# A change to a kernel

A Trainium2 kernel in raw Bass. Each change is traced through the code before it is run; then its result is given, and at the end why.

## The inputs

From the reference program:

~~~python
kernel_name = 'mk_gnn_ffn_d1_gnn_r8_6d8924'
_drawn_inputs = setup_inputs
def setup_inputs(seed: int=0):
    np.random.seed(seed)
    _w = jnp.asarray
    def _rec_inputs():
        import jax
        import jax.numpy as jnp
        _gk = jax.random.key(seed)
        x = -0.0003713 + 1 * jax.random.normal(jax.random.fold_in(_gk, 1), (6250, 256), jnp.float32)
        src = jax.random.randint(jax.random.fold_in(_gk, 2), (200000,), 0, 6250, jnp.int32)
        dst = jax.random.randint(jax.random.fold_in(_gk, 3), (200000,), 0, 6250, jnp.int32)
        _o = jnp.argsort(dst, stable=True)
        src = src[_o]
        dst = dst[_o]
        edge_type_8 = jax.random.randint(jax.random.fold_in(_gk, 12), (200000,), 0, 8, jnp.int32)
        return (x, src, dst, edge_type_8)
    x, src, dst, edge_type_8 = _rec_inputs()
    def _L0_gnn_setup():
        import jax, jax.numpy as jnp
        import numpy as np
        N, E, D, R, L = (6250, 31250, 256, 8, 3)
        key = jax.random.key(seed)
        k = jax.random.split(key, 7)
        scale = 1.0 / np.sqrt(D)
        x = jax.random.normal(k[0], (N, D), dtype=jnp.float32)
        edge_index = jax.random.randint(k[1], (2, E), 0, N, dtype=jnp.int64)
        edge_type = jax.random.randint(k[2], (E,), 0, R, dtype=jnp.int64)
        W_rel = jax.random.normal(k[3], (L, R, D, D), dtype=jnp.float32) * scale
        W_root = jax.random.normal(k[4], (L, D, D), dtype=jnp.float32) * scale
        bias = jax.random.normal(k[5], (L, D), dtype=jnp.float32) * 0.02
        return {'x': x, 'edge_index': edge_index, 'edge_type': edge_type, 'W_rel': W_rel, 'W_root': W_root, 'bias': bias}
    _L0_gnn_all = _L0_gnn_setup()
    _L0_gnn_in = {k: v for k, v in _L0_gnn_all.items() if k in ('W_rel', 'W_root', 'bias')}
    del _L0_gnn_all
    def _L0_ffn_setup():
        import jax, jax.numpy as jnp
        import numpy as np
        EPS = 1e-08
        key = jax.random.key(seed)
        kx, kw, kb = jax.random.split(key, 3)
        B, S, K, N = (64, 512, 256, 256)
        x = jax.random.normal(kx, (B, S, K), dtype=jnp.float32)
        bound_w = np.sqrt(6.0 / K) / np.sqrt(1.0 + 5.0)
        weight = jax.random.uniform(kw, (N, K), dtype=jnp.float32, minval=-bound_w, maxval=bound_w)
        bound_b = 1.0 / np.sqrt(K)
        bias = jax.random.uniform(kb, (N,), dtype=jnp.float32, minval=-bound_b, maxval=bound_b)
        return {'x': x, 'weight': weight, 'bias': bias}
    _L0_ffn_all = _L0_ffn_setup()
    _L0_ffn_in = {k: v for k, v in _L0_ffn_all.items() if k in ('weight', 'bias')}
    del _L0_ffn_all
    return {'x': x, 'src': src, 'dst': dst, 'edge_type_8': edge_type_8, 'L0_gnn_W_rel': _L0_gnn_in['W_rel'], 'L0_gnn_W_root': _L0_gnn_in['W_root'], 'L0_gnn_bias': _L0_gnn_in['bias'], 'L0_ffn_weight': _L0_ffn_in['weight'], 'L0_ffn_bias': _L0_ffn_in['bias']}
def setup_inputs(seed=0):
    import zlib
    import numpy as np
    out = dict(_drawn_inputs(seed))
    spreads = {}
    factors = {'L0_gnn_bias': 8.0, 'L0_ffn_bias': 200.0}
    for name, (base, spread) in spreads.items():
        noise = np.random.default_rng([zlib.crc32(name.encode()), seed]).standard_normal(out[name].shape)
        drawn = base * np.exp(spread * noise) if base else spread * noise
        out[name] = jnp.asarray(drawn.astype(out[name].dtype))
    for name, factor in factors.items():
        out[name] = (out[name] * factor).astype(out[name].dtype)
    return out
~~~

## The kernel

This version passes the check below. Parts that the changes do not touch are left out, as marked.

~~~python
from contextlib import ExitStack
import concourse.bass as bass
from concourse import mybir
N, D, E, R, L = 6250, 256, 200000, 8, 3
P = 128
KH = D // P
TILES = -(-N // P)
LAST_ROWS = N - (TILES - 1) * P
NP_ = TILES * P
CH = 3
TE = CH * P
TPG = 9
GROUPS = -(-E // (TE * TPG))
TRIPLES = GROUPS * TPG
CHUNKS = TRIPLES * CH
WIN = 16
SLOTS = P + WIN
BLOCKS = -(-TRIPLES // P)
FULL_BLOCKS = TRIPLES // P
LAST_TRIPLES = TRIPLES - FULL_BLOCKS * P
FULL_TRIPLES = E // TE
TAIL = E - FULL_TRIPLES * TE
BATCH = 3
BATCHES = TPG // BATCH
AHEAD = TPG
NO_TYPE = 1 << 17
META = 13
XC = 6
XCHUNKS = 8
FETCHED = GROUPS // 2 - 1
HALF = P // 2
LOADS = 32
LN_EPS = 1e-5
LOG_EPS = 1e-8
assert TRIPLES == FULL_TRIPLES + 2 and 0 < TAIL < TE and BLOCKS == FULL_BLOCKS + 1 and TILES == XC * XCHUNKS + 1
assert WIN * R == P and GROUPS > TILES and GROUPS == 2 * FETCHED + 2
def gnn_ffn(nc, x, src, dst, etype, w_rel, w_root, gnn_bias, ffn_w, ffn_b, out):
    fp32, bf16 = mybir.dt.float32, mybir.dt.bfloat16
    i32, u32 = mybir.dt.int32, mybir.dt.uint32
    ALU = mybir.AluOpType
    ACT = mybir.ActivationFunctionType
    AX = mybir.AxisListType.X
    DVE, PE, SCALAR = mybir.EngineType.DVE, mybir.EngineType.PE, mybir.EngineType.Activation
    SP = mybir.EngineType.SP
    ds = bass.ds
    tables = [nc.dram_tensor(f"node_table{i}", [NP_, D], fp32, kind="Internal").ap() for i in range(2)]
    span_dram = nc.dram_tensor("triple_span", [2, BLOCKS * P], fp32, kind="Internal").ap()
    meta_dram = nc.dram_tensor("group_meta", [GROUPS, META], i32, kind="Internal").ap()
    place_dram = nc.dram_tensor("group_place", [GROUPS, 3], fp32, kind="Internal").ap()
    end_dram = nc.dram_tensor("tile_end", [TILES, 1], i32, kind="Internal").ap()
    ctx = ExitStack()
    with ctx:
        def sb(name, shape, dt):
            return ctx.enter_context(nc.sbuf_tensor(name, shape, dt))
        def at(name, shape, dt, base, offset=0):
            return nc.alloc_sbuf_tensor_at(name, shape, dt, offset=base + offset)
        def sem(name):
            return ctx.enter_context(nc.semaphore(name))
        rows = sb("rows", [P, TPG * CH * D], fp32)
        acc_at = nc.sbuf_base + (-nc.sbuf_base) % 32
        acc = sb("acc", [P, TILES + 1, D], fp32)
        wrel_at = nc.sbuf_base + (-nc.sbuf_base) % 32
        wrel = sb("wrel", [P, KH, R * D], fp32)
        x_in = at("x_in", [P, TILES, D], fp32, acc_at)
        edge_bytes = BLOCKS * TE * 4
        edges_at = nc.sbuf_base + (-nc.sbuf_base) % 32
        dst_raw = sb("dst_raw", [P, BLOCKS, TE], i32)
        code_f = sb("code_f", [P, BLOCKS, TE], fp32)
        far_idx = at("far_idx", [1, FETCHED * P], i32, edges_at)
        assert FETCHED * P * 4 <= 2 * edge_bytes
        src_raw = at("src_raw", [P, BLOCKS, TE], i32, wrel_at)
        type_raw = at("type_raw", [P, BLOCKS, TE], i32, wrel_at, edge_bytes)
        assert 2 * edge_bytes <= KH * R * D * 4
        src_f = src_raw[:, :, :].bitcast(fp32)
        key_f = dst_raw[:, :, :].bitcast(fp32)
        wroot = sb("wroot", [P, L, KH, D], fp32)
        bias_bc = sb("bias_bc", [P, L, D], fp32)
        fbias_bc = sb("fbias_bc", [P, D], fp32)
# ... lines 79 to 93 left out
        own_place = sb("own_place", [P, 1], fp32)
        iota_i = sb("iota_i", [P, TILES * R], i32)
        meta_row = sb("meta_row", [1, GROUPS * META], i32)
        end_row = sb("end_row", [1, TILES + 1], i32)
        x_tile = sb("x_tile", [P, D], fp32)
        xT = sb("xT", [P, KH, P], fp32)
# ... lines 100 to 126 left out
        span9 = sb("span9", [GROUPS, 2, TPG], fp32)
        g_f = sb("g_f", [GROUPS, 6], fp32)
        g_range = sb("g_range", [GROUPS, TPG], fp32)
        g_place = sb("g_place", [GROUPS, 3], fp32)
        g_int = sb("g_int", [GROUPS, 2], i32)
        g_meta = sb("g_meta", [GROUPS, META], i32)
        by_tile = sb("by_tile", [TILES, GROUPS], fp32)
        tile_f = sb("tile_f", [TILES, 3], fp32)
        tile_i = sb("tile_i", [TILES, 1], i32)
        w_raw = sb("w_raw", [P, KH, D], fp32)
        w_sgn = sb("w_sgn", [P, KH, D], bf16)
        diag = sb("diag", [P, KH, P], fp32)
        ones = sb("ones", [P, P], fp32)
        banks = [ctx.enter_context(nc.psum_tensor(f"bank{i}", [P, 512], fp32)) for i in range(8)]
        seg = [banks[i][:, 0:D].rearrange("p (h n) -> p h n", h=KH) for i in range(3)]
        out_ps = banks[3][:, 0:D]
        place_ps = banks[4][:, 0:P]
        extra_ps = banks[5][:, 0:D].rearrange("p (h n) -> p h n", h=KH)
        extra_out = banks[5][:, D:2 * D]
        lns_ps, lns_sign_ps = banks[5][:, 0:D], banks[5][:, D:2 * D]
        xT_ps = banks[6][:, 0:D].rearrange("p (h n) -> p h n", h=KH)
        root_ps = banks[6][:, D:2 * D]
# ... lines 149 to 192 left out
        root_loaded = sem("root_loaded")
        biases_loaded = sem("biases_loaded")
        ffn_loaded = sem("ffn_loaded")
        w_ready = sem("w_ready")
        w_transposed = sem("w_transposed")
        w_taken = sem("w_taken")
        far_idx_loaded = sem("far_idx_loaded")
        far_fetched = [[sem(f"far_fetched{l}_{h}") for h in range(2)] for l in range(L)]
        far_copied = sem("far_copied")
        gathered = [sem(f"gathered{k}") for k in range(TPG)]
        onehot_ready = sem("onehot_ready")
        seg_ready = sem("seg_ready")
        agg_added = sem("agg_added")
        agg_ready = sem("agg_ready")
        agg_zeroed = sem("agg_zeroed")
        x_tile_loaded = sem("x_tile_loaded")
        xT_ps_ready = sem("xT_ps_ready")
        xT_ready = sem("xT_ready")
        root_ready = sem("root_ready")
# ... lines 212 to 226 left out
        fin_ready = sem("fin_ready")
        dve_mark, act_mark = sem("dve_mark"), sem("act_mark")
        sp_mark, pe_mark = sem("sp_mark"), sem("pe_mark")
        x_res_loaded = sem("x_res_loaded")
        x1_ready = sem("x1_ready")
# ... lines 232 to 244 left out
        FULL_EDGES = FULL_BLOCKS * P * TE
        REST = FULL_TRIPLES - FULL_BLOCKS * P
        block = ctx.enter_context(nc.Block())
        @block.sync
        def _(sp):
            def load_weights(l):
                for h in range(KH):
                    sp.dma_start(wrel[:, h, :].rearrange("p (r e) -> p r e", r=R),
                                 w_rel[ds(l, 1), :, h * P:(h + 1) * P, :].rearrange("o r p e -> (o p) r e")).then_inc(rel_loaded, 16)
            for c, (lo, hi) in enumerate(x_chunks):
                end = min(hi, TILES - 1)
# ... lines 256 to 259 left out
            for to, of in ((dst_raw, dst), (type_raw, etype)):
                sp.dma_start(to[:, 0:FULL_BLOCKS, :], of[0:FULL_EDGES].rearrange("(b p e) -> p b e", p=P, e=TE)).then_inc(edges_loaded, 16)
                sp.dma_start(to[0:REST, FULL_BLOCKS, :], of[FULL_EDGES:FULL_TRIPLES * TE].rearrange("(p e) -> p e", e=TE)).then_inc(edges_loaded, 16)
                sp.dma_start(to[REST:REST + 1, FULL_BLOCKS, 0:TAIL], of[FULL_TRIPLES * TE:E].unsqueeze(0)).then_inc(edges_loaded, 16)
            sp.dma_start(dst_raw[REST:REST + 1, FULL_BLOCKS, TAIL:TE], dst[E - (TE - TAIL):E].unsqueeze(0)).then_inc(edges_loaded, 16)
            sp.dma_start(dst_raw[REST + 1:REST + 2, FULL_BLOCKS, :], dst[E - TE:E].unsqueeze(0)).then_inc(edges_loaded, 16)
            sp.dma_start(w_raw[:, :, :], ffn_w.rearrange("(h p) k -> p h k", p=P)).then_inc(ffn_loaded, 16)
            sp.dma_start(bias_bc[:, :, :], gnn_bias.unsqueeze(0).to_broadcast([P, L, D])).then_inc(biases_loaded, 16)
            sp.dma_start(fbias_bc[:, :], ffn_b.unsqueeze(0).to_broadcast([P, D])).then_inc(biases_loaded, 16)
            for c, (lo, hi) in enumerate(x_chunks):
                sp.wait_ge(xn_ready, hi)
                sp.dma_start(tables[0][lo * P:hi * P, :].rearrange("(t p) d -> p t d", p=P), x_in[:, lo:hi, :]).then_inc(first_stored, 16)
            sp.wait_ge(span_taken, 1)
            sp.dma_start(span_dram.rearrange("m (b p) -> (m b) p", p=P), span_rows[:, :]).then_inc(span_stored, 16)
            sp.wait_ge(span_stored, 16)
            for m in range(2):
                sp.dma_start(span9[:, m, :], span_dram[m, 0:TRIPLES].rearrange("(g k) -> g k", k=TPG)).then_inc(span_loaded, 16)
            sp.wait_ge(turned, 11)
            load_weights(0)
            full_groups = src[0:(GROUPS - 2) * TPG * TE].rearrange("(g e) -> g e", e=TPG * TE)
            sp.dma_start(far_idx[:, :].rearrange("o (g e) -> o g e", e=P),
                         full_groups[1::2, TPG * TE - P:TPG * TE].unsqueeze(0)).then_inc(far_idx_loaded, 16)
            for l in range(L):
                sp.dma_start(wroot[:, l, :, :], w_root[ds(l, 1), :, :].rearrange("o (h p) e -> (o p) h e", p=P)).then_inc(root_loaded, 16)
            sp.wait_ge(meta_ready, 1)
            sp.dma_start(meta_dram, g_meta[:, :]).then_inc(meta_stored, 16)
            sp.dma_start(place_dram, g_place[:, :]).then_inc(meta_stored, 16)
            sp.wait_ge(meta_stored, 16 * 2)
            sp.dma_start(meta_row[:, :], meta_dram.rearrange("g m -> (g m)").unsqueeze(0)).then_inc(meta_loaded, 16)
            sp.dma_start(place_bc[:, :, :], place_dram.unsqueeze(0).to_broadcast([P, GROUPS, 3])).then_inc(place_loaded, 16)
            sp.wait_ge(ends_ready, 1)
            sp.dma_start(end_dram, tile_i[:, :]).then_inc(ends_stored, 16)
            sp.wait_ge(ends_stored, 16)
            sp.dma_start(end_row[0:1, 1:TILES + 1], end_dram.rearrange("t o -> (t o)").unsqueeze(0)).then_inc(ends_loaded, 16)
            sp.wait_ge(first_stored, 16 * XCHUNKS)
            def fetch(layer):
                sp.wait_ge(far_idx_loaded, 16)
                with sp.Fori(0, FETCHED) as i:
                    sp.wait_ge(far_copied, i * 2 + (layer * 2 * FETCHED + 2))
                    sp.sem_inc(sp_mark, 1)
                    for q in range(P // LOADS):
                        _, nodes = nc.values_load_multi_w_load_instructions(
                            far_idx[0:1, ds(i * P + q * LOADS, LOADS)], engines=[SP], min_val=0, max_val=N - 1,
                            skip_runtime_bounds_check_because="sources are nodes")
                        for m in range(LOADS):
                            p = q * LOADS + m
                            sp.dma_start(far_rows[p:p + 1, :].rearrange("o (a b) -> o a b", a=2),
                                         tables[layer % 2][ds(nodes[m], 1), :].rearrange("o (a b) -> o a b", a=2)
                                         ).then_inc(far_fetched[layer][p // HALF], 16)
            fetch(0)
            for layer in range(L - 1):
                sp.wait_ge(out_ready, (layer + 1) * GROUPS + 1)
                sp.wait_ge(stored, 16 * TILES * (layer + 1) + 16)
                load_weights(layer + 1)
                fetch(layer + 1)
            sp.wait_ge(out_stored, 16 * TILES + 16)
        @block.gpsimd
        def _(pool):
            count = [0]
            def step(ins):
                count[0] += 1
                ins.then_inc(setup, 1)
                pool.wait_ge(setup, count[0])
            def iota_to(to, of, pattern, base, by_partition):
                step(pool.iota(of, pattern=pattern, base=base, channel_multiplier=by_partition))
                step(pool.tensor_copy(to, of))
            pool.memset(src_raw[:, FULL_BLOCKS, :], 0).then_inc(src_padded, 1)
            pool.memset(dst_raw[:, FULL_BLOCKS, :], 0).then_inc(edges_padded, 1)
            pool.memset(type_raw[:, FULL_BLOCKS, :], NO_TYPE).then_inc(edges_padded, 1)
            step(pool.memset(ident[:, :], 1.0))
            step(pool.affine_select(ident[:, :], ident[:, :], pattern=[[1, P]], compare_op=ALU.is_equal,
                                    fill=0.0, base=0, channel_multiplier=-1))
            pool.tensor_copy(ident_bf[:, :], ident[:, :]).then_inc(ident_ready, 1)
            pool.wait_ge(src_loaded, 16 * 5)
            pool.tensor_copy(src_f, src_raw[:, :, :]).then_inc(src_ready, 1)
            iota_to(tile_code[:, :], iota_i[:, :], [[P * R, TILES], [1, R]], 0, 0)
            iota_to(node_code[:, :], iota_i[:, 0:P], [[R, P]], 0, 0)
            iota_to(own_place[:, :], iota_i[:, 0:1], [[0, 1]], 0, 1)
            iota_to(tile_f[:, 0:1], iota_i[0:TILES, 0:1], [[0, 1]], P, P)
            iota_to(tile_f[:, 1:2], iota_i[0:TILES, 0:1], [[0, 1]], 1, 1)
            iota_to(g_f[:, 0:1], iota_i[0:GROUPS, 0:1], [[0, 1]], 0, 1)
            iota_to(by_tile[:, :], iota_i[0:TILES, 0:GROUPS], [[1, GROUPS]], 1, 0)
            step(pool.iota(iota_i[:, 0:P], pattern=[[1, P]], base=0, channel_multiplier=0))
            pool.sem_inc(iota_ready, 1)
            pool.wait_ge(idx_ready, 1)
            for layer in range(L):
                if layer == 0:
                    pool.wait_ge(first_stored, 16 * XCHUNKS)
                else:
                    pool.wait_ge(stored, 16 * TILES * layer + 16)
                for g in range(GROUPS):
                    for k in range(TPG if g < GROUPS - 1 else TPG - 1):
                        n = layer * TRIPLES + g * TPG + k
                        if n >= TPG:
                            pool.wait_ge(seg_ready, n - TPG + 1)
                        for j in range(CH - 1 if g % 2 and k == TPG - 1 else CH):
                            s = (k * CH + j) * D
                            pool.indirect_dma_start(
                                rows[:, s:s + D], None, tables[layer % 2],
                                bass.IndirectOffsetOnAxis(ap=idx[:, g * TPG + k, j:j + 1], axis=0),
                            ).then_inc(gathered[k], 16)
        @block.tensor
        def _(pe):
            pe.sem_inc(xT_ps_ready, 1)
            pe.sem_inc(out_ready, 1)
            extras = pe.alloc_register("pe_extras")
            pe.reg_mov(extras, 0)
            owed = pe.alloc_register("pe_owed")
            pe.reg_mov(owed, 0)
            def products(to, of, hot, k=0, hot_k=0):
                for h in range(KH):
                    for j in range(CH):
                        s = (k * CH + j) * D + h * P
                        last = nc.tensor.matmul(to[:, h, :], of[:, s:s + P], hot[:, hot_k * CH + j, :], start=(j == 0), stop=(j == CH - 1))
                return last
            def last_rows(layer, g):
                k = TPG - 1
                before = layer * 16 * ((GROUPS - 1) * CH - FETCHED)
                copied = layer * 2 * FETCHED
                with pe.If(g % 2 > 0):
                    pe.wait_ge(gathered[k], g * (16 * CH - 8) + (before + 16 * CH - 8))
                    pe.wait_ge(far_copied, g + (copied + 3))
                    pe.sem_inc(pe_mark, 1)
                with pe.Else():
                    pe.wait_ge(gathered[k], g * (16 * CH - 8) + (before + 16 * CH))
                    pe.sem_inc(pe_mark, 1)
            def rows_of(layer, g, k):
                gg = g + layer * GROUPS
                if k < TPG - 1:
                    pe.wait_ge(gathered[k], gg * (16 * CH) + 16 * CH)
                else:
                    with pe.If(g < GROUPS - 1):
                        last_rows(layer, g)
                        pe.sem_inc(pe_mark, 1)
            def extra_products(layer, g, more):
                with pe.If(more > 0):
                    transform(layer, g + layer * GROUPS)
                    pe.reg_mov(owed, 0)
# ... lines 398 to 401 left out
                    with pe.Fori(0, more):
                        with pe.Fori(0, TPG):
                            with pe.Fori(0, R) as r:
                                done = pe.snap(extras, min_val=0, max_val=1 << 20)
                                pe.wait_ge(onehot_x_ready, done + 1)
                                pe.sem_inc(pe_mark, 1)
                                products(extra_ps, rows_x, onehot_x).then_inc(seg_x_ready, 1)
                                pe.wait_ge(sums_x_ready, done + 1)
                                pe.sem_inc(pe_mark, 1)
                                for h in range(KH):
                                    last = nc.tensor.matmul(extra_out, sums_x[:, h, :], wrel[:, h, ds(r * D, D)],
                                                            start=(h == 0), stop=(h == KH - 1))
                                last.then_inc(out_x_ready, 1)
                                pe.reg_add(extras, extras, 1)
                    pe.sem_inc(pe_mark, 1)
            def turn(gg):
                pe.wait_ge(x_tile_loaded, gg * 16 + 16)
                pe.wait_ge(root_used, gg + 1)
                pe.sem_inc(pe_mark, 1)
                for h in range(KH):
                    last = nc.tensor.transpose(xT_ps[:, h, :], x_tile[:, h * P:(h + 1) * P], ident[:, :])
                last.then_inc(xT_ps_ready, 1)
# ... lines 424 to 429 left out
                    def multiply(half):
                        for r in range(R):
                            for h in range(KH):
                                last = nc.tensor.matmul(out_ps, agg[:, half * KH + h, r, 0:P], wrel[:, h, r * D:(r + 1) * D],
                                                        start=(r == 0 and h == 0), stop=(r == R - 1 and h == KH - 1))
                        last.then_inc(out_ready, 1)
# ... lines 436 to 443 left out
            def group(layer, g, late=None):
                gg = g + layer * GROUPS
                _, (more,) = nc.values_load_multi_w_load_instructions(
                    meta_row[0:1, ds(g * META + (TPG + 2), 1)], engines=[PE], min_val=0, max_val=TILES,
                    skip_runtime_bounds_check_because="a count of tiles")
                extra_products(layer, g, more)
                for k in range(TPG):
                    n = g * TPG + (layer * TRIPLES + k)
                    if k % BATCH == 0:
                        pe.wait_ge(onehot_ready, gg * BATCHES + (k // BATCH + 1))
                    if k == TPG - 1:
                        with pe.If(g < GROUPS - 1):
                            last_rows(layer, g)
                            pe.wait_ge(agg_added, n + 1)
                            pe.sem_inc(pe_mark, 1)
                            products(seg[k % 3], rows, onehot[:, k // BATCH, :, :], k, k % BATCH).then_inc(seg_ready, 1)
                        with pe.Else():
                            pe.wait_ge(agg_added, n + 3)
                            pe.sem_inc(seg_ready, 1)
                        pe.sem_inc(pe_mark, 1)
                        continue
                    rows_of(layer, g, k)
                    pe.wait_ge(agg_added, n + 1)
                    pe.sem_inc(pe_mark, 1)
                    products(seg[k % 3], rows, onehot[:, k // BATCH, :, :], k, k % BATCH).then_inc(seg_ready, 1)
                    if k == 1:
                        transform(layer, gg)
                        pe.reg_mov(owed, 1)
                    if late and k == BATCH:
                        with pe.If(g < late[0]):
                            turn_ended(layer, late[1])
                    if late and k == BATCH + 2:
                        with pe.If(g < late[0]):
                            multiply_ended(layer, late[1])
                    if layer == 0 and k == BATCH:
                        turn(gg)
                    if layer == 0 and k == BATCH + 2:
                        pe.wait_ge(root_loaded, 16 * L)
                        pe.wait_ge(xT_ready, gg + 1)
                        pe.sem_inc(pe_mark, 1)
                        for h in range(KH):
                            last = nc.tensor.matmul(root_ps, xT[:, h, :], wroot[:, 0, h, :], start=(h == 0), stop=(h == KH - 1))
                        last.then_inc(root_ready, 1)
            pe.wait_ge(ident_ready, 1)
            def turn_edges(of, first_bank):
                for j in range(CH):
                    for b in range(FULL_BLOCKS):
                        last = nc.tensor.transpose(banks[first_bank + j][:, b * P:(b + 1) * P], of[:, b, j * P:(j + 1) * P], ident[:, :])
                    last.then_inc(turned, 1)
            def turn_last(of, bank, first):
                for j in range(CH):
                    c = first + j * LAST_TRIPLES
                    last = nc.tensor.transpose(banks[bank][:, c:c + LAST_TRIPLES], of[0:LAST_TRIPLES, FULL_BLOCKS, j * P:(j + 1) * P],
                                               ident[0:LAST_TRIPLES, 0:LAST_TRIPLES])
                return last
# ... lines 499 to 580 left out
        def _(act):
            def sums_of(t):
                return acc[:, ds(t, 1), :].rearrange("p o d -> p (o d)")
            act.sem_inc(stored, 16)
            act.sem_inc(out_stored, 16)
            act.wait_ge(src_padded, 1)
            act.dma_start(src_raw[:, 0:FULL_BLOCKS, :], src[0:FULL_EDGES].rearrange("(b p e) -> p b e", p=P, e=TE)).then_inc(src_loaded, 16)
            act.dma_start(src_raw[0:REST, FULL_BLOCKS, :], src[FULL_EDGES:FULL_TRIPLES * TE].rearrange("(p e) -> p e", e=TE)).then_inc(src_loaded, 16)
            act.dma_start(src_raw[REST:REST + 1, FULL_BLOCKS, 0:TAIL], src[FULL_TRIPLES * TE:E].unsqueeze(0)).then_inc(src_loaded, 16)
            act.dma_start(src_raw[REST:REST + 1, FULL_BLOCKS, TAIL:TE], src[E - (TE - TAIL):E].unsqueeze(0)).then_inc(src_loaded, 16)
            act.dma_start(src_raw[REST + 1:REST + 2, FULL_BLOCKS, :], src[E - TE:E].unsqueeze(0)).then_inc(src_loaded, 16)
            for c, (lo, hi) in enumerate(x_chunks):
                act.wait_ge(var_ready, c + 1)
# ... lines 594 to 610 left out
            act.wait_ge(biases_loaded, 32)
            act.wait_ge(first_stored, 16 * XCHUNKS)
            nc.scalar.copy(acc[:, :, :], bias_bc[:, 0:1, :].to_broadcast([P, TILES + 1, D])).then_inc(acc_set, 1)
            act.wait_ge(w_transposed, 1)
            for m in range(KH):
                nc.scalar.copy(wT[:, :, m * P:(m + 1) * P], banks[m][:, 0:D].rearrange("p (h n) -> p h n", h=KH))
                nc.scalar.copy(wsT[:, :, m * P:(m + 1) * P],
                               banks[2 + m][:, :].bitcast(bf16)[:, 0:D].rearrange("p (h n) -> p h n", h=KH))
            nc.scalar.copy(wmax_bc[:, :], banks[7][:, 0:D]).then_inc(w_taken, 1)
            act.wait_ge(meta_loaded, 16)
            act.wait_ge(ends_loaded, 16)
            act.dma_start(x_tile[:, :], tables[0][0:P, :]).then_inc(x_tile_loaded, 16)
            def group(layer, g, late=None):
                gg = g + layer * GROUPS
                act.wait_ge(out_ready, gg + 1)
                act.sem_inc(act_mark, 1)
                nc.scalar.copy(agg[:, ds((g + 1) % 2 * KH, KH), :, :].rearrange("p h r s -> p (h r s)"),
                               zero_col[:, :].to_broadcast([P, KH * R * SLOTS])).then_inc(agg_zeroed, 1)
                if late:
                    with act.If(g < late[0]):
                        ended(layer, late[1])
                if layer == 0:
                    act.wait_ge(xT_ps_ready, gg + 2)
                    act.sem_inc(act_mark, 1)
                    nc.scalar.copy(xT[:, :, :], xT_ps).then_inc(xT_ready, 1)
                    tile = act.value_load(meta_row[0:1, ds(g * META + (TPG + 3), 1)], min_val=0, max_val=TILES - 1)
                    act.dma_start(x_tile[:, :], tables[0][ds(tile * P, P), :]).then_inc(x_tile_loaded, 16)
                if late and layer < L - 1:
                    with act.If(g < late[0]):
                        next_sums(layer, late[1])
            def next_sums(layer, t):
                done = t + layer * TILES
                act.wait_ge(next_ready, done + 1)
                act.sem_inc(act_mark, 1)
                nc.scalar.copy(sums_of(t), next_ps).then_inc(acc_set, 1)
            def ended(layer, t, last=False):
                if layer < L - 1:
                    done = t + layer * TILES
                    act.wait_ge(nextT_ps_ready, done + 1)
                    act.sem_inc(act_mark, 1)
                    nc.scalar.copy(nextT[:, :, :], nextT_ps).then_inc(nextT_ready, 1)
                    return
                act.wait_ge(var_ready, t + (XCHUNKS + 1))
                act.sem_inc(act_mark, 1)
                nc.scalar.activation(moments[:, TILES, 1:2], moments[:, TILES, 1:2], ACT.Sqrt, bias=eps_col[:, :]).then_inc(std_ready, 1)
                if not last:
                    with act.If(t < TILES - 2):
                        row = nc.s_assert_within(t * P + P, P, (TILES - 2) * P, skip_runtime_bounds_check_because="the branch is taken where a full tile follows")
                        act.dma_start(xres[:, :], x[ds(row, P), :]).then_inc(x_res_loaded, 16)
                    with act.Else():
                        act.dma_start(xres[0:LAST_ROWS, :], x[(TILES - 1) * P:N, :]).then_inc(x_res_loaded, 16)
                act.wait_ge(z_ready, t + 1)
                act.sem_inc(act_mark, 1)
                nc.scalar.activation(sgn[:, :], z[:, :], ACT.Sign).then_inc(sgn_ready, 1)
                act.wait_ge(mag_transposed, t + 1)
                act.sem_inc(act_mark, 1)
                nc.scalar.copy(magT[:, :, :], mag_ps).then_inc(magT_ready, 1)
                nc.scalar.copy(sgnT[:, :, :], sgn_ps).then_inc(sgnT_ready, 1)
                act.wait_ge(lns_ready, t + 1)
                act.sem_inc(act_mark, 1)
                nc.scalar.activation(osgn[:, :], lns_sign_ps, ACT.Sign).then_inc(osgn_ready, 1)
                act.wait_ge(out_done, t + 2)
                act.sem_inc(act_mark, 1)
                if last:
                    act.dma_start(out[(TILES - 1) * P:N, :], res[0:LAST_ROWS, :]).then_inc(out_stored, 16)
                else:
                    row = nc.s_assert_within(t * P, 0, (TILES - 2) * P, skip_runtime_bounds_check_because="the last tile comes behind the loop")
                    act.dma_start(out[ds(row, P), :], res[:, :]).then_inc(out_stored, 16)
            def finish_sums(layer, t, end):
                done = t + layer * TILES
                act.wait_ge(group_done, end + (layer * GROUPS + 2))
                act.wait_ge(stored, done * 16 + 16)
                act.sem_inc(act_mark, 1)
                nc.scalar.activation(new_x[:, :], sums_of(t), ACT.Relu).then_inc(fin_ready, 1)
                act.wait_ge(fin_ready, done + 1)
                act.sem_inc(act_mark, 1)
                act.dma_start(tables[(layer + 1) % 2][ds(t * P, P), :], new_x[:, :]).then_inc(stored, 16)
            for layer in range(L):
                if layer == L - 1:
# ... lines 690 to 695 left out
                with act.Fori(1, TILES) as t:
                    _, (start, end) = nc.values_load_multi_w_load_instructions(
                        end_row[0:1, ds(t, 2)], engines=[SCALAR], min_val=0, max_val=GROUPS)
                    with act.If(end > start):
                        with act.Fori(start, end) as g:
                            group(layer, g, (start + 1, t - 1))
                    with act.Else():
                        ended(layer, t - 1)
                        if layer < L - 1:
                            next_sums(layer, t - 1)
                    if layer < L - 1:
                        finish_sums(layer, t, end)
                    act.sem_inc(act_mark, 1)
                ended(layer, TILES - 1, last=True)
                if layer < L - 1:
# ... lines 711 to 714 left out
        def _(dve):
            def sums_of(t):
                return acc[:, ds(t, 1), :].rearrange("p o d -> p (o d)")
            steps = [0]
            def chained(ins):
                steps[0] += 1
                ins.then_inc(prep_step, 1)
                dve.wait_ge(prep_step, steps[0])
            nc.vector.memset(x_in[:, TILES - 1, :], 0.0).then_inc(x_padded, 1)
            nc.vector.memset(eps_col[:, :], LN_EPS)
            nc.vector.memset(zero_col[:, :], 0.0)
            nc.vector.memset(one_row[:, :], 1.0)
            nc.vector.memset(end_row[0:1, 0:1], 0)
            dve.sem_inc(agg_added, 3)
            dve.sem_inc(root_used, 1)
            dve.sem_inc(out_done, 1)
            dve.sem_inc(group_done, 2)
            dve.sem_inc(agg_ready, 1)
            dve.sem_inc(far_copied, 2)
            def statistics(c):
                lo, hi = x_chunks[c]
                dve.wait_ge(x_loaded[c], 32 if c == XCHUNKS - 1 else 16)
                for t in range(lo, hi):
                    last = nc.vector.bn_stats(stats[:, t - lo, :], x_in[:, t, :])
                last.then_inc(stats_ready, 1)
                dve.wait_ge(stats_ready, c + 1)
                for t in range(lo, hi):
                    last = nc.vector.bn_aggr(moments[:, t, :], stats[:, t - lo, :])
                last.then_inc(var_ready, 1)
            def scales(c):
                lo, hi = x_chunks[c]
                dve.wait_ge(std_ready, c + 1)
                nc.vector.reciprocal(moments[:, lo:hi, 1:2], moments[:, lo:hi, 1:2]).then_inc(inv_ready, 1)
                dve.wait_ge(inv_ready, c + 1)
                nc.vector.scalar_tensor_tensor(shift[:, lo:hi, :], moments[:, lo:hi, 0:1], -1.0, moments[:, lo:hi, 1:2],
                                               ALU.mult, ALU.mult).then_inc(shift_ready, 1)
# ... lines 751 to 766 left out
            dve.wait_ge(code_ready, 1)
            chained(nc.vector.scalar_tensor_tensor(key_f, type_raw[:, :, :], float(WIN), dst_raw[:, :, :], ALU.mult, ALU.add))
            for b in range(BLOCKS):
                last = nc.vector.tensor_scalar(key_f[:, b, :], key_f[:, b, :], span[:, 0, b:b + 1], None, ALU.subtract)
# ... lines 771 to 813 left out
            def make_onehots(g, b):
                return nc.vector.tensor_tensor(
                    onehot[:, b, :, :], place_ps.unsqueeze(1).to_broadcast([P, BATCH * CH, P]),
                    key[:, ds(g * TPG + b * BATCH, BATCH), :].rearrange("p t c -> p (t c)").unsqueeze(2).to_broadcast([P, BATCH * CH, P]),
                    ALU.is_equal)
# ... lines 819 to 832 left out
            dve.wait_ge(ends_loaded, 16)
            def held(g):
                if not isinstance(g, int):
                    dve.sem_inc(dve_mark, 1)
            def extra_tiles(layer, g, first, more):
                gg = g + layer * GROUPS
                with dve.If(more > 0):
                    groups = dve.snap(spread, min_val=0, max_val=1 << 20)
                    dve.wait_ge(rows_landed, groups + 1)
                    dve.wait_ge(group_done, gg + 2)
                    dve.sem_inc(dve_mark, 1)
                    with dve.Fori(0, more) as i:
                        tile = nc.s_assert_within(first + i, 0, TILES - 1, skip_runtime_bounds_check_because="the group's greatest destination lies in the last of these tiles")
                        with dve.Fori(0, TPG * R) as q:
                            k, r = q // R, q % R
                            done = dve.snap(extras, min_val=0, max_val=1 << 20)
                            nc.vector.tensor_copy(rows_x[:, :], rows[:, ds(k * (CH * D), CH * D)]).then_inc(rows_x_ready, 1)
                            nc.vector.tensor_scalar(code_x[:, :], code[:, ds(k + g * TPG, 1), :].rearrange("p o c -> p (o c)"),
                                                    tile_code[:, ds(tile * R + r, 1)], None, ALU.subtract).then_inc(code_x_ready, 1)
                            dve.wait_ge(code_x_ready, done + 1)
                            dve.wait_ge(rows_x_ready, done + 1)
                            dve.sem_inc(dve_mark, 1)
                            nc.vector.tensor_tensor(onehot_x[:, :, :], node_code[:, :].unsqueeze(1).to_broadcast([P, CH, P]),
                                                    code_x[:, :].unsqueeze(2).to_broadcast([P, CH, P]), ALU.is_equal).then_inc(onehot_x_ready, 1)
                            dve.wait_ge(seg_x_ready, done + 1)
                            dve.sem_inc(dve_mark, 1)
                            nc.vector.tensor_copy(sums_x[:, :, :], extra_ps).then_inc(sums_x_ready, 1)
                            dve.wait_ge(out_x_ready, done + 1)
                            dve.sem_inc(dve_mark, 1)
                            nc.vector.tensor_tensor(sums_of(tile), extra_out, sums_of(tile), ALU.add).then_inc(acc_x_added, 1)
                            dve.wait_ge(acc_x_added, done + 1)
                            dve.sem_inc(dve_mark, 1)
                            dve.reg_add(extras, extras, 1)
                    dve.reg_add(spread, spread, 1)
                    dve.sem_inc(dve_mark, 1)
            def take_fetched(layer, g):
                for h in range(2):
                    dve.wait_ge(far_fetched[layer][h], g * (8 * HALF) + 8 * HALF)
                held(g)
                s = (TPG * CH - 1) * D
                nc.vector.tensor_copy(rows[:, s:s + D], far_rows[:, :]).then_inc(far_copied, 2)
            def group(layer, g, late=None):
                gg = g + layer * GROUPS
                if layer < L - 1 and g % 2 and g < GROUPS - 1:
                    take_fetched(layer, g)
                if layer == L - 1:
                    with dve.If(g < GROUPS - 1):
                        with dve.If(g % 2 > 0):
                            take_fetched(layer, g)
                        dve.sem_inc(dve_mark, 1)
                _, places = nc.values_load_multi_w_load_instructions(
                    meta_row[0:1, ds(g * META, TPG)], engines=[DVE], min_val=0, max_val=P - 1,
                    skip_runtime_bounds_check_because="each was masked to a place in a tile")
                _, (root, first, more) = nc.values_load_multi_w_load_instructions(
                    meta_row[0:1, ds(g * META + TPG, 3)], engines=[DVE], min_val=0, max_val=TILES,
                    skip_runtime_bounds_check_because="a tile or the place behind the last one, a tile, and a count of tiles")
                first = nc.s_assert_within(first, 0, TILES - 1, skip_runtime_bounds_check_because="the tile of a node")
                extra_tiles(layer, g, first, more)
                half = ds(g % 2 * KH, KH)
                last_group = layer < L - 1 and g == GROUPS - 1
                dve.wait_ge(agg_zeroed, gg + 1)
                held(g)
                for k in range(TPG):
                    n = g * TPG + (layer * TRIPLES + k)
                    def add():
                        dve.wait_ge(seg_ready, n + 1)
                        dve.wait_ge(agg_added, n + 3)
                        held(g)
                        window = agg[:, half, :, ds(places[k], WIN)]
                        nc.vector.tensor_tensor(window, seg[k % 3].rearrange("p h (r w) -> p h r w", r=R), window, ALU.add).then_inc(agg_added, 1)
                    def no_edge():
                        dve.wait_ge(agg_added, n + 3)
                        dve.sem_inc(agg_added, 1)
                    if k < TPG - 1:
                        add()
                    elif layer < L - 1:
                        (add if g < GROUPS - 1 else no_edge)()
                    else:
                        with dve.If(g < GROUPS - 1):
                            add()
                        with dve.Else():
                            no_edge()
                        dve.sem_inc(dve_mark, 1)
                    if k % BATCH == BATCH - 1 and not (k == TPG - 1 and last_group):
                        make_onehots(g + 1, k // BATCH).then_inc(onehot_ready, 1)
# ... lines 918 to 926 left out
                held(g)
                nc.vector.tensor_tensor(agg[:, half, :, 0:WIN], agg[:, half, :, 0:WIN], agg[:, half, :, P:SLOTS], ALU.add).then_inc(agg_ready, 1)
                if last_group:
                    make_onehots(g + 1, BATCHES - 1).then_inc(onehot_ready, 1)
# ... lines 931 to 941 left out
            def link(t, k, ins):
                ins.then_inc(dve_step, 1)
                dve.wait_ge(dve_step, t * 7 + (k + 1))
                dve.sem_inc(dve_mark, 1)
            def normalise(t):
                dve.wait_ge(x_res_loaded, t * 16 + 16)
                dve.wait_ge(out_done, t + 1)
                dve.sem_inc(dve_mark, 1)
                nc.vector.scalar_tensor_tensor(x1[:, :], sums_of(t), 0.0, xres[:, :], ALU.max, ALU.add).then_inc(x1_ready, 1)
                dve.wait_ge(x1_ready, t + 1)
                dve.sem_inc(dve_mark, 1)
                nc.vector.bn_stats(stats[:, 0, :], x1[:, :]).then_inc(stats_ready, 1)
                dve.wait_ge(stats_ready, t + (XCHUNKS + 1))
                dve.sem_inc(dve_mark, 1)
                nc.vector.bn_aggr(moments[:, TILES, :], stats[:, 0, :]).then_inc(var_ready, 1)
# ... lines 957 to 967 left out
            def scaled(t):
                link(t, 1, nc.vector.tensor_scalar(mag[:, :], mag[:, :], LOG_EPS, None, ALU.add))
                link(t, 2, nc.vector.reduce_max(mmax[:, 0:1], mag[:, :], AX))
                link(t, 3, nc.vector.reciprocal(mmax[:, 1:2], mmax[:, 0:1]))
                nc.vector.tensor_scalar(mag[:, :], mag[:, :], mmax[:, 1:2], None, ALU.mult).then_inc(mag_ready, 1)
                link(t, 4, nc.vector.tensor_tensor(x1[:, :], x1[:, :], fbias_bc[:, :], ALU.add))
            def result(t):
                dve.wait_ge(osgn_ready, t + 1)
                dve.sem_inc(dve_mark, 1)
                link(t, 5, nc.vector.scalar_tensor_tensor(z[:, :], lns_ps, mmax[:, 0:1], wmax_bc[:, :], ALU.mult, ALU.mult))
                link(t, 6, nc.vector.tensor_tensor(z[:, :], z[:, :], osgn[:, :], ALU.mult))
                dve.wait_ge(out_stored, t * 16 + 16)
                dve.sem_inc(dve_mark, 1)
                nc.vector.tensor_tensor(res[:, :], z[:, :], x1[:, :], ALU.add).then_inc(out_done, 1)
            def tile_end(t):
                normalise(t)
                magnitudes(t)
                scaled(t)
                result(t)
# ... lines 987 to 1007 left out
_INS = ["x", "src", "dst", "edge_type_8", "L0_gnn_W_rel", "L0_gnn_W_root", "L0_gnn_bias", "L0_ffn_weight", "L0_ffn_bias"]
_OUTS = [((N, D), "float32")]
def kernel(**inputs):
# ... lines 1011 to 1016 left out
    for name in _INS:
        a = _np.ascontiguousarray(inputs[name])
        arrays[f"in_{name}_dram"] = a
        args.append(nc.dram_tensor(f"in_{name}_dram", a.shape, _mybir.dt.from_np(a.dtype), kind="ExternalInput").ap())
    for i, (shape, dtype) in enumerate(_OUTS):
        dt = _mybir.dt.from_np(_np.dtype(dtype))
        args.append(nc.dram_tensor(f"out_{i}_dram", shape, dt, kind="ExternalOutput").ap())
# ... lines 1024 to 1028 left out
~~~

## The check

Each version is built for the chip and then run in the instruction-level simulator with its race detector on. The run must end, and the outputs must be finite and agree with the reference within bounds. A version can fail by a data race, a semaphore race, a deadlock, NaN or inf, wrong values, a read of memory that it has not written, or a refusal by the build. The simulator fills memory that was never written with NaN and refuses most reads of bytes that still belong to an earlier tile.

## Change 1, to the kernel above

~~~diff
--- before.py
+++ after.py
@@ -30,10 +30,12 @@
 FETCHED = GROUPS // 2 - 1
 HALF = P // 2
 LOADS = 32
+QUARTERS = P // LOADS
+SLOW_FETCHED = (GROUPS - 2) // QUARTERS
 LN_EPS = 1e-5
 LOG_EPS = 1e-8
 assert TRIPLES == FULL_TRIPLES + 2 and 0 < TAIL < TE and BLOCKS == FULL_BLOCKS + 1 and TILES == XC * XCHUNKS + 1
-assert WIN * R == P and GROUPS > TILES and GROUPS == 2 * FETCHED + 2
+assert WIN * R == P and GROUPS > TILES and GROUPS == 2 * FETCHED + 2 and GROUPS == QUARTERS * SLOW_FETCHED + 2
 def gnn_ffn(nc, x, src, dst, etype, w_rel, w_root, gnn_bias, ffn_w, ffn_b, out):
     fp32, bf16 = mybir.dt.float32, mybir.dt.bfloat16
     i32, u32 = mybir.dt.int32, mybir.dt.uint32
@@ -66,7 +68,7 @@
         edges_at = nc.sbuf_base + (-nc.sbuf_base) % 32
         dst_raw = sb("dst_raw", [P, BLOCKS, TE], i32)
         code_f = sb("code_f", [P, BLOCKS, TE], fp32)
-        far_idx = at("far_idx", [1, FETCHED * P], i32, edges_at)
+        far_idx = at("far_idx", [2, FETCHED * P], i32, edges_at)
         assert FETCHED * P * 4 <= 2 * edge_bytes
         src_raw = at("src_raw", [P, BLOCKS, TE], i32, wrel_at)
         type_raw = at("type_raw", [P, BLOCKS, TE], i32, wrel_at, edge_bytes)
@@ -133,9 +135,12 @@
         by_tile = sb("by_tile", [TILES, GROUPS], fp32)
         tile_f = sb("tile_f", [TILES, 3], fp32)
         tile_i = sb("tile_i", [TILES, 1], i32)
+        slow_at = nc.sbuf_base + (-nc.sbuf_base) % 32
         w_raw = sb("w_raw", [P, KH, D], fp32)
         w_sgn = sb("w_sgn", [P, KH, D], bf16)
         diag = sb("diag", [P, KH, P], fp32)
+        slow_rows = at("slow_rows", [LOADS, 2 * QUARTERS, D // 2], fp32, slow_at)
+        assert QUARTERS * D * 4 <= KH * (D * 6 + P * 4)
         ones = sb("ones", [P, P], fp32)
         banks = [ctx.enter_context(nc.psum_tensor(f"bank{i}", [P, 512], fp32)) for i in range(8)]
         seg = [banks[i][:, 0:D].rearrange("p (h n) -> p h n", h=KH) for i in range(3)]
@@ -199,6 +204,9 @@
         far_idx_loaded = sem("far_idx_loaded")
         far_fetched = [[sem(f"far_fetched{l}_{h}") for h in range(2)] for l in range(L)]
         far_copied = sem("far_copied")
+        slow_fetched = [sem(f"slow_fetched{l}") for l in range(L)]
+        slow_copied = sem("slow_copied")
+        last_gathered = sem("last_gathered")
         gathered = [sem(f"gathered{k}") for k in range(TPG)]
         onehot_ready = sem("onehot_ready")
         seg_ready = sem("seg_ready")
@@ -277,8 +285,11 @@
             sp.wait_ge(turned, 11)
             load_weights(0)
             full_groups = src[0:(GROUPS - 2) * TPG * TE].rearrange("(g e) -> g e", e=TPG * TE)
-            sp.dma_start(far_idx[:, :].rearrange("o (g e) -> o g e", e=P),
+            sp.dma_start(far_idx[0:1, :].rearrange("o (g e) -> o g e", e=P),
                          full_groups[1::2, TPG * TE - P:TPG * TE].unsqueeze(0)).then_inc(far_idx_loaded, 16)
+            groups_too = src[0:(GROUPS - 1) * TPG * TE].rearrange("(g e) -> g e", e=TPG * TE)
+            sp.dma_start(far_idx[1:2, 0:SLOW_FETCHED * P].rearrange("o (g e) -> o g e", e=P),
+                         groups_too[QUARTERS::QUARTERS, TPG * TE - P:TPG * TE].unsqueeze(0)).then_inc(far_idx_loaded, 16)
             for l in range(L):
                 sp.dma_start(wroot[:, l, :, :], w_root[ds(l, 1), :, :].rearrange("o (h p) e -> (o p) h e", p=P)).then_inc(root_loaded, 16)
             sp.wait_ge(meta_ready, 1)
@@ -293,7 +304,7 @@
             sp.dma_start(end_row[0:1, 1:TILES + 1], end_dram.rearrange("t o -> (t o)").unsqueeze(0)).then_inc(ends_loaded, 16)
             sp.wait_ge(first_stored, 16 * XCHUNKS)
             def fetch(layer):
-                sp.wait_ge(far_idx_loaded, 16)
+                sp.wait_ge(far_idx_loaded, 32)
                 with sp.Fori(0, FETCHED) as i:
                     sp.wait_ge(far_copied, i * 2 + (layer * 2 * FETCHED + 2))
                     sp.sem_inc(sp_mark, 1)
@@ -352,12 +363,13 @@
                         n = layer * TRIPLES + g * TPG + k
                         if n >= TPG:
                             pool.wait_ge(seg_ready, n - TPG + 1)
-                        for j in range(CH - 1 if g % 2 and k == TPG - 1 else CH):
+                        fetched = g % 2 or (layer and g and g % QUARTERS == 0)
+                        for j in range(CH - 1 if fetched and k == TPG - 1 else CH):
                             s = (k * CH + j) * D
                             pool.indirect_dma_start(
                                 rows[:, s:s + D], None, tables[layer % 2],
                                 bass.IndirectOffsetOnAxis(ap=idx[:, g * TPG + k, j:j + 1], axis=0),
-                            ).then_inc(gathered[k], 16)
+                            ).then_inc(last_gathered if k * CH + j == TPG * CH - 1 else gathered[k], 16)
         @block.tensor
         def _(pe):
             pe.sem_inc(xT_ps_ready, 1)
@@ -374,15 +386,16 @@
                 return last
             def last_rows(layer, g):
                 k = TPG - 1
-                before = layer * 16 * ((GROUPS - 1) * CH - FETCHED)
                 copied = layer * 2 * FETCHED
-                with pe.If(g % 2 > 0):
-                    pe.wait_ge(gathered[k], g * (16 * CH - 8) + (before + 16 * CH - 8))
-                    pe.wait_ge(far_copied, g + (copied + 3))
-                    pe.sem_inc(pe_mark, 1)
-                with pe.Else():
-                    pe.wait_ge(gathered[k], g * (16 * CH - 8) + (before + 16 * CH))
-                    pe.sem_inc(pe_mark, 1)
+                pe.wait_ge(gathered[k], (g + layer * (GROUPS - 1)) * (16 * (CH - 1)) + 16 * (CH - 1))
+                pe.wait_ge(far_copied, g + (copied + 2))
+                if layer == 0:
+                    pe.wait_ge(last_gathered, g // 2 * 16 + 16)
+                else:
+                    before = 16 * (GROUPS // 2) + (layer - 1) * 16 * (SLOW_FETCHED + 1)
+                    pe.wait_ge(last_gathered, (g + 2) // QUARTERS * 16 + (before + 16))
+                    pe.wait_ge(slow_copied, g + ((layer - 1) * QUARTERS * SLOW_FETCHED + 1))
+                pe.sem_inc(pe_mark, 1)
             def rows_of(layer, g, k):
                 gg = g + layer * GROUPS
                 if k < TPG - 1:
@@ -617,6 +630,7 @@
                 nc.scalar.copy(wsT[:, :, m * P:(m + 1) * P],
                                banks[2 + m][:, :].bitcast(bf16)[:, 0:D].rearrange("p (h n) -> p h n", h=KH))
             nc.scalar.copy(wmax_bc[:, :], banks[7][:, 0:D]).then_inc(w_taken, 1)
+            act.wait_ge(far_idx_loaded, 32)
             act.wait_ge(meta_loaded, 16)
             act.wait_ge(ends_loaded, 16)
             act.dma_start(x_tile[:, :], tables[0][0:P, :]).then_inc(x_tile_loaded, 16)
@@ -638,6 +652,19 @@
                 if late and layer < L - 1:
                     with act.If(g < late[0]):
                         next_sums(layer, late[1])
+                if layer:
+                    with act.If(g < GROUPS - 2):
+                        fetch(layer, g)
+            def fetch(layer, g):
+                act.wait_ge(slow_copied, g + ((layer - 1) * QUARTERS * SLOW_FETCHED + 1))
+                act.sem_inc(act_mark, 1)
+                _, nodes = nc.values_load_multi_w_load_instructions(
+                    far_idx[1:2, ds(g * LOADS, LOADS)], engines=[SCALAR], min_val=0, max_val=N - 1,
+                    skip_runtime_bounds_check_because="sources are nodes")
+                for m in range(LOADS):
+                    act.dma_start(slow_rows[m:m + 1, ds(g % QUARTERS * 2, 2), :],
+                                  tables[layer % 2][ds(nodes[m], 1), :].rearrange("o (a b) -> o a b", a=2)
+                                  ).then_inc(slow_fetched[layer], 16)
             def next_sums(layer, t):
                 done = t + layer * TILES
                 act.wait_ge(next_ready, done + 1)
@@ -731,6 +758,7 @@
             dve.sem_inc(group_done, 2)
             dve.sem_inc(agg_ready, 1)
             dve.sem_inc(far_copied, 2)
+            dve.sem_inc(slow_copied, QUARTERS)
             def statistics(c):
                 lo, hi = x_chunks[c]
                 dve.wait_ge(x_loaded[c], 32 if c == XCHUNKS - 1 else 16)
@@ -871,14 +899,29 @@
                 held(g)
                 s = (TPG * CH - 1) * D
                 nc.vector.tensor_copy(rows[:, s:s + D], far_rows[:, :]).then_inc(far_copied, 2)
+            def take_slow(layer, g):
+                dve.wait_ge(slow_fetched[layer], g * (16 * P // QUARTERS))
+                held(g)
+                s = (TPG * CH - 1) * D
+                for q in range(QUARTERS):
+                    last = nc.vector.tensor_copy(rows[q * LOADS:(q + 1) * LOADS, s:s + D], slow_rows[:, 2 * q:2 * q + 2, :].rearrange("p a b -> p (a b)"))
+                last.then_inc(slow_copied, QUARTERS)
             def group(layer, g, late=None):
                 gg = g + layer * GROUPS
                 if layer < L - 1 and g % 2 and g < GROUPS - 1:
                     take_fetched(layer, g)
+                if layer == 1 and g and g % QUARTERS == 0:
+                    take_slow(layer, g)
                 if layer == L - 1:
                     with dve.If(g < GROUPS - 1):
                         with dve.If(g % 2 > 0):
                             take_fetched(layer, g)
+                        with dve.Else():
+                            with dve.If(g > 0):
+                                with dve.If(g % QUARTERS < 1):
+                                    take_slow(layer, g)
+                                dve.sem_inc(dve_mark, 1)
+                            dve.sem_inc(dve_mark, 1)
                         dve.sem_inc(dve_mark, 1)
                 _, places = nc.values_load_multi_w_load_instructions(
                     meta_row[0:1, ds(g * META, TPG)], engines=[DVE], min_val=0, max_val=P - 1,
~~~

### Trace

1. Hunks in order.
- Constants: `QUARTERS = P // LOADS` and `SLOW_FETCHED`, plus an assert term.
- `far_idx` grows to two partitions.
- `slow_rows` [32, 8, 128] fp32 is laid over `w_raw`, `w_sgn`, `diag`.
- Semaphores `slow_fetched[l]`, `slow_copied`, `last_gathered` are added.
- SP: a second index load goes into partition 1 of `far_idx`; the wait becomes 32.
- Pool: the third gather of k = 8 is skipped for more groups in layers 1 and 2, and increments `last_gathered`.
- PE: `last_rows` gets new waits.
- ACT: a wait on `far_idx_loaded`, and a new `fetch` at the end of `group`.
- DVE: `slow_copied` seeded with 4; `take_slow` added.

2. Constants. TE·TPG = 3456, so GROUPS = 58, TRIPLES = 522, FETCHED = 28, QUARTERS = 4 and SLOW_FETCHED = 56 // 4 = 14. The assert 4·14 + 2 = 58 holds. `far_idx` takes 3584·4 = 14336 bytes per partition against 2·7680 = 15360.

3. Is the index load the right shape? `groups_too` has 57 rows; `[4::4]` gives 4, 8, ..., 56, which is 14 rows of 128, or 1792 elements. The destination is `far_idx[1:2, 0:1792]`. It sits behind `sp.wait_ge(turned, 11)`, as the first row does, so the bytes it covers are released by the same wait. Two DMAs increment `far_idx_loaded`, and both consumers wait for the total, 32. The Trainium skill's DMA page warns that intermediate counts say nothing when DMAs share a semaphore; only the full sum is used here.

4. `slow_rows` bytes: 8·128·4 = 4096 per partition. Beneath it are `w_raw` 2048, `w_sgn` 1024 and `diag` 1024, together 4096, an exact fit with sizes that are multiples of 32. Could ACT overwrite weights still being read? ACT passes `act.wait_ge(w_transposed, 1)` and copies banks 0 to 3 and 7 well before layer 1. The PE uses are mostly in left-out lines, but the banks holding their products have been taken by then.

5. Pool and PE counts. `gathered[8]` gets two DMAs for each of groups 0 to 56: 57·32 per layer. PE waits `(g + layer*57)*32 + 32`, which matches for g = 0, 30 and 56.
`last_gathered`, layer 0: even groups, 29 of them; at g = 0 the wait is 16, at g = 1 it is 16, at g = 56 it is 464. It agrees.
Layer 1: unskipped groups are 0, 2, 6, ..., 54, which is 15 = SLOW_FETCHED + 1. The wait index `(g+2)//4 + 1` gives 1 at g = 0 and 1, 2 at g = 2 to 5, 3 at g = 6, and 15 at g = 54 and 56. The base is 464, then 464 + 240 for layer 2.
Pool issues k = 8 of a group only after `seg_ready` for k = 8 of the group before, so no two uses of these semaphores overlap across groups.

6. `far_copied` wait fell from g + 3 to g + 2 for odd groups. The value goes 2, 4, 6: at g = 1 a wait of 3 needs the first copy; at g = 2 a wait of 4 is already met; at g = 55 a wait of 57 needs 58. Layer 1 adds 56. An increment of 2 crosses each odd threshold once, so the weaker number admits nothing earlier.

7. `slow_copied` starts at 4 and gains 4 per take. ACT and PE wait g + 1 in layer 1: g = 3 needs 4, g = 4 needs 5 and gets 8, g = 55 needs 56, g = 56 needs 57 and gets 60. Layer 2 adds 56: g = 0 needs 57 and has 60.
`take_slow` waits g·512: at g = 4, 2048, which is 4 fetches of 32 DMAs at 16. ACT cannot start fetch 4 until the take at group 4, so the sum is exact.

8. Which rows go where? Fetch g reads indices 32g to 32g + 31, into columns 2·(g % 4). The take copies quarter q to partitions 32q onward. For g = 0 to 3 this is group 4; for 52 to 55 it is group 56, indices 1664 to 1791. The copy has one tensor input and output starts at 0, 32, 64, 96. The first three copies carry no increment, but the last in the same DVE queue does, and ACT or PE waits on that.

9. Deadlock? DVE group 4 waits for ACT fetches 0 to 3. Fetch 3 follows `out_ready` for group 3 and the ended-tile work of group 3. None of the printed lines there needs DVE group 4. `finish_sums` comes after the fetch of its last group, so DVE entering the next group finds the fetches issued. Fetch 4 then needs the take that DVE makes at the start of group 4. No cycle shows.

10. `rows` reuse: DVE overwrites the last chunk at group g after `add` of group g − 1 waited for `seg_ready` of k = 8. Pool's next gather into that chunk follows `seg_ready` of a group whose PE waits covered both copies. Ordered.

11. Does `fetch(layer, 0)` read a finished table? It reads `tables[layer % 2]`, whose tile 48 was stored by ACT's last `finish_sums` of the previous layer. That function waited `done*16 + 16`, covering tiles 0 to 47 only. In the printed path, group 0 waits `out_ready` of 59, reached before that store, and `slow_copied` of 1, seeded. The Trainium skill states that two DMAs through one queue are not ordered, so the shared queue does not close this; a wait on `stored` would.
Fetch 1 is safe: `out_ready` 60 follows gathers for which Pool waited on `stored`.

12. How exposed is fetch 0? Only nodes 6144 to 6249 lie in the late tile, 106 of 6250; with 32 random sources the chance of touching one is about 42 percent. The lines between the layers (690 to 695 and 711 to 713) are left out and may hold a wait; this cannot be settled from the print. `ended`, `next_sums` and the zeroing copy also stand between store and read, so stale values are unlikely in time.

13. ACT registers: 32 loads as on SP, beside loop variables of `t`, `g`, `start`, `end`. The Trainium skill does not give a register count. Dynamic offsets use `%` and `ds`, forms already in the kernel.

14. Weighing. Counts, layout and reuse agree throughout. The riskiest access is fetch 0 of layers 1 and 2 against the last store; no printed line closes it, and it turns into a data race only if no unseen wait stands there and one of 32 sources lies in the last tile. A pass is forecast as slightly more likely, with a data race as the main alternative.

Verdict before the run: it passes the check (chance of passing: 56 in 100).

### Result

The version passed the check.

## Why change 1 passed

A near version was refused by the build:

~~~text
AssertionError: Cannot rearrange SBTensorHandle or PSumTensorHandle across different partitions
  line 601, in gnn_ffn: @block.scalar
  line 728, in _: group(layer, g)
  line 665, in group: fetch(layer, g)
  line 673, in fetch: act.dma_start(slow_rows[m:m + 1, ds(g % QUARTERS, 1), :].rearrange("o q (a b) -> (o q) a b", a=2),
~~~

From that version to this one (the hunks that bear on the fault; one other is left out):

~~~diff
--- before.py
+++ after.py
@@ -140,5 +140,5 @@
         w_sgn = sb("w_sgn", [P, KH, D], bf16)
         diag = sb("diag", [P, KH, P], fp32)
-        slow_rows = at("slow_rows", [LOADS, QUARTERS, D], fp32, slow_at)
+        slow_rows = at("slow_rows", [LOADS, 2 * QUARTERS, D // 2], fp32, slow_at)
         assert QUARTERS * D * 4 <= KH * (D * 6 + P * 4)
         ones = sb("ones", [P, P], fp32)
@@ -671,5 +663,5 @@
                     skip_runtime_bounds_check_because="sources are nodes")
                 for m in range(LOADS):
-                    act.dma_start(slow_rows[m:m + 1, ds(g % QUARTERS, 1), :].rearrange("o q (a b) -> (o q) a b", a=2),
+                    act.dma_start(slow_rows[m:m + 1, ds(g % QUARTERS * 2, 2), :],
                                   tables[layer % 2][ds(nodes[m], 1), :].rearrange("o (a b) -> o a b", a=2)
                                   ).then_inc(slow_fetched[layer], 16)
@@ -913,5 +905,5 @@
                 s = (TPG * CH - 1) * D
                 for q in range(QUARTERS):
-                    last = nc.vector.tensor_copy(rows[q * LOADS:(q + 1) * LOADS, s:s + D], slow_rows[:, q, :])
+                    last = nc.vector.tensor_copy(rows[q * LOADS:(q + 1) * LOADS, s:s + D], slow_rows[:, 2 * q:2 * q + 2, :].rearrange("p a b -> p (a b)"))
                 last.then_inc(slow_copied, QUARTERS)
             def group(layer, g, late=None):
~~~

The fragile place is how one row of `slow_rows` is handed to a DMA. The source row is given as two halves of 128, by `.rearrange("o (a b) -> o a b", a=2)`, and in both versions the destination is given as [1, 2, 128] too.

In the near version the buffer was `[LOADS, QUARTERS, D]`. Its destination used `.rearrange("o q (a b) -> (o q) a b", a=2)`, which merges partition dimension `o` with free dimension `q`. The builder's message refuses exactly that: "Cannot rearrange SBTensorHandle or PSumTensorHandle across different partitions". Both merged sizes were 1, and it was refused all the same. The rule comes from the message; the SBUF page's rule that an operand's partitions come from dim 0 alone points the same way.

This version allocates `[LOADS, 2 * QUARTERS, D // 2]`, so `slow_rows[m:m + 1, ds(g % QUARTERS * 2, 2), :]` already has the shape. The DVE read joins only free dimensions, `"p a b -> p (a b)"`. The bytes are unchanged: 8·128·4 = 4·256·4 = 4096 per partition.

One more hunk between the versions is left out of the print; the message points at the destination of the DMA in `fetch`, which is printed, and the near version never ran. The PE waits of this version recount correctly: 29·16 = 464 for `last_gathered` in layer 0, then 15·16 = 240 per later layer.

The trace in hindsight. The forecast was right. The counts in steps 5 to 8 carried it: 57·32 per layer on `gathered[8]`, 4·32·16 = 2048 at the first take, and thresholds 57 against 60 at group 56.

The gap is in the operand forms. Step 8 gives the columns as 2·(g % 4) and step 13 accepts `%` and `ds`, but neither tests whether a rearrange touches the partition dimension, which is where the near version broke.

Step 4 rested partly on left-out uses of the weights, step 12 on a guess about timing. The result settles step 13's register doubt for the build. On fetch 0 against the last store (steps 11, 12) no race was reported; whether an unseen wait orders them is not shown by the print.

To carry over. When a DMA into an on-chip buffer is written to match a split source row, check that no rearrange merges the partition dimension with another, even at size 1; a buffer allocated with the split in its free dimensions needs only a slice.
